# A change to a kernel

A Trainium2 kernel in raw Bass for eight cores. Each change is traced through the code before it is run; then its result is given, and at the end why.

## The inputs

From the reference program:

~~~python
kernel_name = 'mk_audio_tower_d1_tok_audfeat1024_r4_edd173'
~~~

The reference program's inputs, by name, type and shape, before any split over the cores:

~~~text
x: float32 [128, 250, 256]
L0_tok_w: float32 [256, 256]
L0_attn_time_maa_x: float32 [256]
L0_attn_time_maa_wkvrg: float32 [5, 256]
L0_attn_tm_w1: float32 [256, 160]
L0_attn_tm_w2: float32 [5, 32, 256]
L0_attn_time_decay: float32 [256]
L0_attn_td_w1: float32 [256, 64]
L0_attn_td_w2: float32 [64, 256]
L0_attn_time_faaaa: float32 [16, 16]
L0_attn_Wr: float32 [256, 256]
L0_attn_Wk: float32 [256, 256]
L0_attn_Wv: float32 [256, 256]
L0_attn_Wg: float32 [256, 256]
L0_attn_Wo: float32 [256, 256]
L0_attn_ln_w: float32 [256]
L0_attn_ln_b: float32 [256]
L0_ffn_combine_weights: float32 [2048, 8]
L0_ffn_top_idx: int32 [512, 8]
L0_ffn_W1: float32 [8, 256, 1024]
L0_ffn_b1: float32 [8, 1024]
L0_ffn_W2: float32 [8, 1024, 256]
L0_ffn_b2: float32 [8, 256]
~~~

## The kernel

This version passes the check below. Parts that the changes do not touch are left out, as marked.

~~~python
from contextlib import ExitStack
import concourse.bass as bass
from concourse import mybir
F32 = mybir.dt.float32
I32 = mybir.dt.int32
BF16 = mybir.dt.bfloat16
ALU = mybir.AluOpType
ACT = mybir.ActivationFunctionType
AX_X = mybir.AxisListType.X
P = 128
C = 256
NC = C // P
T = 125
B = 128
NCORES = 8
BL = B // NCORES
EPS = 1e-5
SIZES = (4, 4, 4, 4)
NG = len(SIZES)
assert sum(SIZES) == BL
STARTS = tuple(sum(SIZES[:g]) * T for g in range(NG))
GB = max(SIZES)
GT = GB * T
K = 16
HEADS = P // K
LORA = 32
NMIX = 5
DW = 64
UNITS = NC * K
BATCH = 4
BATCHES = UNITS // BATCH
QUAD = 32
VREP_RING, RING, RS_RING = 4, 4, 10
PADS, MADE = 3, 6
E, CAP, FF, NTOK = 8, 512, 1024, 2048
NF = FF // P
TPE = CAP // P
NQ = E * NF
HID_RING, H_BANKS = 4, 2
EARLY = 5
MOE = "moe"
MSEQ = -(-NTOK // T)
MFULL = MSEQ // NCORES
MT = MFULL * T + NTOK - (MSEQ - 1) * T
MTILES = -(-MT // P)
PLACES = 104
PASSES = -(-MT // PLACES)
assert PLACES <= P
assert MSEQ == NCORES * MFULL + 1 and MT <= STARTS[NG - 2]
COL = {"maa_x": 0, "maa": NC, "decay": NC * 6, "u": NC * 7, "ln_w": NC * 8, "ln_b": NC * 9}
NPAR = NC * 10
AHEAD_SLOT = {"tok0": 17, "tok1": 18, "mean": 21, "var": 25}
AHEAD_STEP = {"diff": 10, "gate": 20, "cent": 23, "xn": 28, "sx": 28, "xxx": 30}
SOONER = {1: 8}
FRONT_SLOT = {"m": 0, "m4": 1, "td": 6, "ww0": 8, "ww1": 8, "k0": 10, "k1": 11, "v0": 13, "v1": 14, "r0": 15, "r1": 16,
              "g0": 22, "g1": 23,
              **{f"delta{f}{c}": (3, 5, 7, 9, 12)[f] for f in range(NMIX) for c in range(NC)}}
RUK_SLOT = {"ruk0": 24, "ruk1": 26}
SCAN_SLOT = {"var0": 27}
TAIL_SLOT = {"var1": 9, "out0": 18, "out1": 20}
TAKE_0, TAKE_1 = 23, 7
YLAG = 5
FRONT_BANKS, TAIL_BANKS = 5, 1
NORM_WALK, FIRST_STEP_WALK, STEP_LAG = NG, NG + 1, -2
NORM_SLOT = {"mean": 2, "var": 7, "turn0": 14, "turn1": 15, "turn2": 16}
GATHER_AT, TAKE_STEP, SCATTER_AT, LISTS_STEP = 1, 2, 4, 1
MATCH_STEP = 5
LAYER_LAG = 2
STEPS, STEP_SLOTS = 1, 1
def walks():
    def at(g):
        return g if 0 <= g < NG else None
    return [(at(s + 1), at(s), at(s - 1), at(s - 2)) for s in range(-1, NG + 3)]
def steps_of(n, u):
    at = (n - FIRST_STEP_WALK) * UNITS + u - STEP_LAG
    return [q for q in range(at * STEPS // STEP_SLOTS, (at + 1) * STEPS // STEP_SLOTS) if 0 <= q < NQ]
def ahead_at(step, g):
    return (AHEAD_SLOT | AHEAD_STEP)[step] - SOONER.get(g, 0)
def pe_uses(kind):
    uses = []
# ... lines 81 to 88 left out
    if kind == "tail":
        for n in range(len(walks())):
            for u in range(UNITS):
                for q in steps_of(n, u):
                    e, step = divmod(q, NF)
# ... lines 94 to 101 left out
FRONT_TURN = {(use, g): n for n, (_, _, use, g) in enumerate(pe_uses("front"))}
TAIL_TURN = {(use, g): n for n, (_, _, use, g) in enumerate(pe_uses("tail"))}
def value_of(u):
    return u % BATCH * (K // BATCH) + u % K // BATCH
def lora_rows(f):
    first = f * LORA if f < NMIX - 1 else (f - 1) * LORA
    return slice(first, first + LORA)
def wait(eng, sem, value):
    if value > 0:
        eng.wait_ge(sem, value)
def tower(nc, d):
    with ExitStack() as ctx:
        def sb(name, shape, dt=F32):
            return ctx.enter_context(nc.sbuf_tensor(name, shape, dt))
        def ps(name):
            return ctx.enter_context(nc.psum_tensor(name, [P, 512], F32))
        def sem(name):
            return ctx.enter_context(nc.semaphore(name))
# ... lines 120 to 132 left out
        ahead_buf = sb("ahead_buf", [P, 6 * NC * GT])
        def ahead_part(first, chunks):
            return ahead_buf[:, first * GT:(first + chunks) * GT].rearrange("p (c n) -> p c n", n=GT)
        x_in = ahead_part(0, 2 * NC)
# ... lines 137 to 142 left out
        xn = sb("xn", [P, NC, GB, T + 1])
        sx = sb("sx", [P, NC, GT])
        m_buf = sb("m_buf", [P, 3 * GT])
# ... lines 146 to 148 left out
        w_s = sb("w_s", [P, 2, NC, GB, T])
        k_s = sb("k_s", [P, 2, NC, GT])
        r_s = sb("r_s", [P, 2, NC, GB, T])
        v_f = sb("v_f", [P, 2, NC, GT])
        gate = sb("gate", [P, 2, NC, GT])
        y_now = sb("y_now", [P, 2, NC, GT])
        vrep = sb("vrep", [P, VREP_RING, GT])
# ... lines 156 to 161 left out
        slots = sb("slots", [P, P])
        slot_col = sb("slot_col", [P, 1])
        b1 = sb("b1", [P, E, NF])
        b2 = sb("b2", [E, C])
        h_moe = sb("h_moe", [P, NC, MT])
        idx = sb("idx", [P, E * TPE], I32)
        idx_f = sb("idx_f", [P, E * TPE])
        row_of = sb("row_of", [P, E, E], BF16)
        pos8 = sb("pos8", [E, MT])
        scale8 = sb("scale8", [E, MT])
        pos_t = sb("pos_t", [P, MTILES, E])
        most8 = sb("most8", [E, 1])
        most = sb("most", [1, 1])
        overflow = sb("overflow", [1, 1], I32)
        x_rows = sb("x_rows", [P, MTILES, C])
        flat_f = x_f[:].rearrange("p f c n -> p (f c n)")
        same = flat_f[:, 0:E * TPE * MT // 2].bitcast(BF16).rearrange("p (t n) -> p t n", n=MT)
        flat_gate = gate[:].rearrange("p a c n -> p (a c n)")
        ids = flat_gate[:, 0:MT]
        own_w, present, places, ones8 = (flat_gate[0:E, (n + 1) * MT:(n + 2) * MT] for n in range(4))
        w2 = ahead_buf[:, 0:2 * NF * C].rearrange("p (s n c) -> p s n c", s=2, n=NF)
        moe_cent, moe_sq, moe_xn = (ahead_buf[:, 2 * NF * C + n * NC * MT:2 * NF * C + (n + 1) * NC * MT]
                                    .rearrange("p (c n) -> p c n", n=MT) for n in range(3))
        scale_wide, pos_wide = (t.rearrange("p s n -> p (s n)").rearrange("p (s n) -> p s n", s=2)
                                for t in (moe_cent, moe_sq))
        w1 = flat_f[:, 0:2 * NC * FF].rearrange("p (s c f) -> p s c f", s=2, c=NC)
        hid = flat_f[:, 2 * NC * FF:2 * NC * FF + HID_RING * PLACES].rearrange("p (s n) -> p s n", s=HID_RING)
        x_got = m_buf[:, 0:2 * NC * PLACES].rearrange("p (s n) -> p s n", s=2)
        o_rows = m_buf[:, 2 * C:4 * C].rearrange("p (s n) -> p s n", s=2)
        pick = sx[:].rearrange("p c n -> p (c n)")[:, 0:2 * MTILES * PLACES] \
            .rearrange("p (s j n) -> p s j n", s=2, j=MTILES)
        spread = xn[:].rearrange("p c b t -> p (c b t)")[:, 0:2 * MT].rearrange("p (s n) -> p s n", s=2)
        front_bank = [ps(f"front{n}") for n in range(FRONT_BANKS)]
        tail_bank = [ps(f"tail{n}") for n in range(TAIL_BANKS)]
        y_ps = ps("y_ps")
        kv = ps("kv")
        h_banks, o_bank, sum_banks = front_bank[0:H_BANKS], front_bank[2], front_bank[3:5]
        params_ready = sem("params_ready")
        lists_ready = sem("lists_ready")
        biases_ready = sem("biases_ready")
        picks_made = sem("picks_made")
        same_ready = sem("same_ready")
        counted = sem("counted")
        count_step = sem("count_step")
        pos_ready = sem("pos_ready")
        turned = sem("turned")
        turned_read = sem("turned_read")
        flag_ready = sem("flag_ready")
        moe_squared = sem("moe_squared")
# ... lines 211 to 215 left out
        h_filled = sem("h_filled")
        hid_ready = sem("hid_ready")
        hid_used = sem("hid_used")
        o_ready = sem("o_ready")
        lists_wide = [sem(f"lists_wide{n}") for n in range(2)]
        spread_made = sem("spread_made")
        outputs_padded = sem("outputs_padded")
        scattered = sem("scattered")
        places_moved = sem("places_moved")
        moe_summed = sem("moe_summed")
# ... lines 226 to 232 left out
        w_v_ready = sem("w_v_ready")
        front_filled = [sem(f"front_filled{n}") for n in range(FRONT_BANKS)]
        front_read = [sem(f"front_read{n}") for n in range(FRONT_BANKS)]
        tail_filled = [sem(f"tail_filled{n}") for n in range(TAIL_BANKS)]
        tail_read = [sem(f"tail_read{n}") for n in range(TAIL_BANKS)]
        x_loaded = sem("x_loaded")
        diff_ready = sem("diff_ready")
        gated = sem("gated")
        h_ready = sem("h_ready")
        res_ready = sem("res_ready")
        squared = sem("squared")
        rstd_ready = sem("rstd_ready")
        xn_ready = sem("xn_ready")
        sx_ready = sem("sx_ready")
        xxx_ready = sem("xxx_ready")
        xf_ready = sem("xf_ready")
        xw_ready = sem("xw_ready")
        decay_ready = sem("decay_ready")
        r_copied = sem("r_copied")
        vrep_loaded = [sem(f"vrep_loaded{n}") for n in range(VREP_RING)]
        kv_ready = sem("kv_ready")
        v_stored = [[sem(f"v_stored{n}{c}") for c in range(NC)] for n in range(2)]
        scanned = sem("scanned")
        rs_ready = sem("rs_ready")
        y_part = sem("y_part")
        y_read = sem("y_read")
        y_squared = sem("y_squared")
        yrstd_ready = sem("yrstd_ready")
        yn_ready = sem("yn_ready")
        affine_ready = sem("affine_ready")
        z_ready = sem("z_ready")
        stored = sem("stored")
        x_dram = d["x"].rearrange("a (c p) n -> p (a c) n", p=P)
        out_dram = d["out"].rearrange("(c p) n -> p c n", p=P)
        def place(use, g):
            if (use, g) in FRONT_TURN:
                turn, n = divmod(FRONT_TURN[use, g], FRONT_BANKS)
                return front_bank[n], turn, front_filled[n], front_read[n]
            turn, n = divmod(TAIL_TURN[use, g], TAIL_BANKS)
            return tail_bank[n], turn, tail_filled[n], tail_read[n]
        def bank_of(use, g):
            return place(use, g)[0]
        def read_sem(use, g):
            return place(use, g)[3]
        def free(eng, use, g):
            _, turn, _, read = place(use, g)
            wait(eng, read, turn)
        def filled(eng, use, g):
            _, turn, fill, _ = place(use, g)
            wait(eng, fill, turn + 1)
        def was_read(eng, use, g):
            _, turn, _, read = place(use, g)
            wait(eng, read, turn + 1)
        def cols(g):
            return MT if g == MOE else SIZES[g] * T
        def by_seq(ap):
            return ap.rearrange("p (b t) -> p b t", t=T)
        def moe_cols(g):
            return min(max(MT - STARTS[g], 0), cols(g))
        def stores(count):
            return sum(moe_cols(g) < cols(g) for g in range(max(count, 0)))
        w1_dram = d["W1"].rearrange("e (c p) f -> e p c f", p=P)
        w2_dram = d["W2"].rearrange("e (n p) c -> e p n c", p=P)
        def rows_of(j):
            return min(P, MT - j * P)
        def load_w1(eng, e):
            eng.dma_start(w1[:, e % 2], w1_dram[e % E]).then_inc(w_loaded[e % 2], 16)
        def load_w2(eng, e):
            eng.dma_start(w2[:, e % 2], w2_dram[e % E]).then_inc(w_loaded[e % 2], 16)
        def load_lists(eng, e):
            for wide, source in ((scale_wide, scale8), (pos_wide, pos8)):
                eng.dma_start(wide[:, e % 2, :],
                              source[e % E:e % E + 1, :].unsqueeze(1).to_broadcast([1, P, MT])) \
                    .then_inc(lists_wide[e % 2], 16)
        def if_overflow(engine):
            engine.wait_ge(flag_ready, 1)
            return engine.If(engine.value_load(overflow[0:1, 0:1], min_val=0, max_val=1) > 0)
        block = ctx.enter_context(nc.Block())
        def each_slot(eng_slot):
            for n, stages in enumerate(walks()):
                for u in range(UNITS):
                    eng_slot(n, u, *stages)
        def load_x(eng, g):
            eng.dma_start(x_in[:, :, 0:cols(g)], x_dram[:, :, STARTS[g]:STARTS[g] + cols(g)]).then_inc(x_loaded, 16)
        def load_square(eng, tile, name, done):
            eng.dma_start(tile[:], d[name].rearrange("(c p) n -> p c n", p=P)).then_inc(done, 16)
        SMALL = 1 + NMIX + 2 + 4
        def make_diff(engine, g):
            engine.tensor_tensor(diff[:, :, 0:cols(g)], x_in[:, 0:NC, 0:cols(g)], x_in[:, NC:2 * NC, 0:cols(g)],
                                 ALU.subtract).then_inc(diff_ready, 1)
        def make_sx(engine, g):
            for c in range(NC):
                last = engine.tensor_tensor(by_seq(sx[:, c, 0:cols(g)]), xn[:, c, 0:SIZES[g], 0:T],
                                            xn[:, c, 0:SIZES[g], 1:T + 1], ALU.subtract)
            last.then_inc(sx_ready, 1)
        @block.sync
        def _(sp):
# ... lines 330 to 342 left out
            sp.dma_start(slots[:], d["slots"]).then_inc(biases_ready, 16)
            sp.dma_start(slot_col[:], d["slot_col"]).then_inc(biases_ready, 16)
            sp.dma_start(b1[:], d["b1"].rearrange("p (e n) -> p e n", e=E)).then_inc(biases_ready, 16)
            sp.dma_start(b2[:], d["b2"]).then_inc(biases_ready, 16)
            def spread_values(u, g):
                c, v = u // K, value_of(u)
                if u % K == 0:
                    sp.wait_ge(v_stored[g % 2][c], 16 * (g // 2 + 1))
                wait(sp, kv_ready, g * UNITS + u - VREP_RING + 1)
                rows = d["v_rows"][g % 2, c, v * HEADS:(v + 1) * HEADS, 0:cols(g)]
                sp.dma_start(vrep[:, u % VREP_RING, 0:cols(g)], rows.unsqueeze(0).to_broadcast([K, HEADS, cols(g)])) \
                    .then_inc(vrep_loaded[u % VREP_RING], 16)
            def slot(n, u, ahead, front, scan, tail):
                if scan is not None:
                    spread_values(u, scan)
                if n == NORM_WALK and u == 8:
                    sp.wait_ge(xn_ready, NG)
                    sp.wait_ge(res_ready, NG)
                    filled(sp, "m4", NG - 1)
                    for e in range(2):
# ... lines 363 to 379 left out
            sp.wait_ge(moe_summed, NC)
            sp.dma_start(out_dram[:, :, 0:MT], h_moe[:]).then_inc(moe_stored, 16)
            sp.wait_ge(moe_stored, 16)
        @block.tensor
        def _(pe):
            pe.wait_ge(made, MADE)
            pe.wait_ge(tok_ready, 16)
            def dense(use, g, weights, moving):
                bank, _, fill, _ = place(use, g)
                free(pe, use, g)
                for i in range(NC):
                    last = nc.tensor.matmul(bank[:, 0:cols(g)], weights(i), moving(i)[:, 0:cols(g)],
                                            start=(i == 0), stop=(i == NC - 1))
                last.then_inc(fill, 1)
            def single(use, g, weights, moving):
                bank, _, fill, _ = place(use, g)
                free(pe, use, g)
                nc.tensor.matmul(bank[:, 0:cols(g)], weights, moving[:, 0:cols(g)], start=True, stop=True) \
                    .then_inc(fill, 1)
            def choose_rows():
                pe.wait_ge(picks_made, E + 1)
                for t in range(E * TPE):
                    if t % TPE == 0:
                        pe.wait_ge(same_ready, t // TPE + 1)
                    last = nc.tensor.matmul(y_ps[0:E, 0:MT], row_of[:, t // TPE, :], same[:, t, :],
                                            start=(t == 0), stop=(t == E * TPE - 1))
                last.then_inc(counted, 1)
            def turn_places():
                pe.wait_ge(pos_ready, 1)
                for j in range(MTILES):
                    rows = slice(j * P, j * P + rows_of(j))
                    nc.tensor.transpose(y_ps[0:rows_of(j), j * E:(j + 1) * E], pos8[:, rows], ident[0:E, 0:E])
                at = MTILES * E
                nc.tensor.transpose(y_ps[0:1, at:at + E], most8[:], ident[0:E, 0:E]).then_inc(turned, 1)
            def norm_use(use, g):
                bank, _, fill, _ = place(use, g)
# ... lines 416 to 421 left out
                elif use == "var":
                    pe.wait_ge(moe_squared, 1)
                    dense(use, g, lambda i: mean_w[:], lambda i: moe_sq[:, i, :])
                else:
                    j = int(use[-1])
                    pe.wait_ge(moe_xn_ready, 1)
                    free(pe, use, g)
                    for i in range(NC):
                        last = nc.tensor.transpose(bank[0:rows_of(j), i * P:(i + 1) * P],
                                                   moe_xn[:, i, j * P:j * P + rows_of(j)], ident[:])
                    last.then_inc(fill, 1)
            def gather(e):
                pe.wait_ge(pick_ready, e + 1)
                if e == 0:
                    for j in range(MTILES):
                        was_read(pe, f"turn{j}", MOE)
                bank, _, fill, _ = place(f"gather{e}", MOE)
                free(pe, f"gather{e}", MOE)
                for i in range(NC):
                    for j in range(MTILES):
                        last = nc.tensor.matmul(bank[:, i * PLACES:(i + 1) * PLACES], x_rows[:, j, i * P:(i + 1) * P],
                                                pick[:, e % 2, j, :], start=(j == 0), stop=(j == MTILES - 1))
                last.then_inc(fill, 1)
            def first_layer(q):
                e, n = divmod(q, NF)
                if n == 0:
                    pe.wait_ge(w_loaded[e % 2], 32 * (e // 2 + 1))
                    was_read(pe, f"gather{e}", MOE)
                wait(pe, hid_ready, q - H_BANKS + 1)
                for i in range(NC):
                    last = nc.tensor.matmul(h_banks[q % H_BANKS][:, 0:PLACES], w1[:, e % 2, i, n * P:(n + 1) * P],
                                            x_got[:, e % 2, i * PLACES:(i + 1) * PLACES],
                                            start=(i == 0), stop=(i == NC - 1))
                last.then_inc(h_filled, 1)
            def second_layer(q):
                e, n = divmod(q, NF)
                pe.wait_ge(hid_ready, q + 1)
                if n == 0:
                    wait(pe, o_ready, e)
                nc.tensor.matmul(o_bank[0:PLACES, 0:C], hid[:, q % HID_RING, :], w2[:, e % 2, n, :],
                                 start=(n == 0), stop=(n == NF - 1)).then_inc(hid_used, 1)
            def scatter(e):
                if e == 0:
                    pe.wait_ge(biases_ready, 16 * 4)
                    for c in range(NC):
                        nc.tensor.matmul(sum_banks[c][:, 0:MT], b2[:, c * P:(c + 1) * P], scale8[:], start=True,
                                         stop=False, skip_group_check=True)
                pe.wait_ge(o_ready, e + 1)
                pe.wait_ge(spread_made, e + 1)
                for c in range(NC):
                    last = nc.tensor.matmul(sum_banks[c][:, 0:MT], o_rows[:, e % 2, c * P:(c + 1) * P],
                                            spread[:, e % 2, :], start=False, stop=True, skip_group_check=True)
                last.then_inc(scattered, 1)
            def expert_step(q):
                e, n = divmod(q, NF)
                if q == 0:
                    gather(0)
                first_layer(q)
                if n == GATHER_AT and e + 1 < E:
                    gather(e + 1)
                if q >= LAYER_LAG:
                    second_layer(q - LAYER_LAG)
                if n == SCATTER_AT and e > 0:
                    scatter(e - 1)
                if q == NQ - 1:
                    for late in range(NQ - LAYER_LAG, NQ):
                        second_layer(late)
                    scatter(e)
            def front_use(use, g):
                chunk = int(use[-1]) if use[-1].isdigit() else 0
                out = slice(chunk * P, (chunk + 1) * P)
                if use in ("tok0", "tok1"):
                    wait(pe, diff_ready, g + 1)
                    dense(use, g, lambda i: w_tok[:, i, out], lambda i: diff[:, i, :])
                elif use == "mean":
                    wait(pe, h_ready, g + 1)
                    dense(use, g, lambda i: mean_w[:], lambda i: h2[:, i, :])
# ... lines 499 to 501 left out
                elif use in ("m", "m4"):
                    if g == 0 and use == "m":
                        pe.wait_ge(small_ready, 16 * SMALL)
                    wait(pe, xxx_ready, (g + 1) * NC)
                    first = 0 if use == "m" else LORA
                    dense(use, g, lambda i: tm_w1[:, i, first:first + P], lambda i: sq_xxx[:, i, :])
                elif use.startswith("delta"):
                    f = int(use[-2])
                    was_read(pe, "m" if f < NMIX - 1 else "m4", g)
                    single(use, g, tm_w2[:, f, out], m_a if f < NMIX - 1 else m_b)
                elif use == "td":
                    wait(pe, xw_ready, g + 1)
# ... lines 514 to 525 left out
            def tail_use(use, g):
                c = int(use[-1])
                if use in ("ruk0", "ruk1"):
                    was_read(pe, f"r{c}", g)
                    single(use, g, head_u[:, c, :], rk[:, c, :])
                elif use in ("var0", "var1"):
                    wait(pe, y_squared, g * NC + c + 1)
                    single(use, g, head_mean[:], y_sq[:, c, :])
                else:
                    wait(pe, z_ready, g * NC + NC)
                    dense(use, g, lambda i: w_o[:, i, c * P:(c + 1) * P], lambda i: y[:, g % 2, i, :])
            def sum_keys(b, g):
                c, j = divmod(b, K // BATCH)
                wait(pe, rs_ready, g * UNITS + (b + 1) * BATCH)
                if j == 0:
                    wait(pe, y_read, g * NC + c)
                for q in range(BATCH):
                    u = b * BATCH + q
                    last = nc.tensor.matmul(y_ps[q * QUAD:(q + 1) * QUAD, 0:cols(g)], value_sum[:, j, :],
                                            rs[:, (g * UNITS + u) % RS_RING, 0:cols(g)], start=(j == 0),
                                            stop=(j == K // BATCH - 1))
                last.then_inc(y_part, 1)
# ... lines 548 to 579 left out
        def _(dve):
# ... lines 581 to 588 left out
            nc.vector.memset(state[:, :, 0:1], 0.0).then_inc(made, 1)
            nc.vector.memset(xn[:, :, :, 0:1], 0.0).then_inc(made, 1)
            def set_up():
                dve.wait_ge(small_ready, 16 * SMALL)
# ... lines 593 to 604 left out
                last.then_inc(w_v_ready, 1)
            def compare_lists(first, last_expert):
                if first == 0:
                    dve.wait_ge(lists_ready, 16 * 4)
                    nc.vector.tensor_copy(idx_f[:], idx[:]).then_inc(count_step, 1)
                    dve.wait_ge(count_step, 1)
                for t in range(first * TPE, last_expert * TPE):
                    last = nc.vector.tensor_scalar(same[:, t, :], ids, idx_f[:, t:t + 1], None, ALU.is_equal)
                    if t % TPE == TPE - 1:
                        last.then_inc(same_ready, 1)
            def place_rows():
                dve.wait_ge(counted, 1)
                count = y_ps[0:E, 0:MT]
                nc.vector.memset(ones8, 1.0).then_inc(count_step, 1)
                nc.vector.tensor_tensor(scale8[:], count, own_w, ALU.mult).then_inc(count_step, 1)
                nc.vector.tensor_scalar(present, count, 1.0, None, ALU.min).then_inc(count_step, 1)
                dve.wait_ge(count_step, 4)
                nc.vector.tensor_tensor_scan(places, ones8, present, 0.0, ALU.mult, ALU.add).then_inc(count_step, 1)
                dve.wait_ge(count_step, 5)
                nc.vector.tensor_tensor(places, places, present, ALU.mult).then_inc(count_step, 1)
                dve.wait_ge(count_step, 6)
                nc.vector.tensor_reduce(most8[:], places, AX_X, ALU.max)
                nc.vector.tensor_scalar(pos8[:], places, -1.0, None, ALU.add).then_inc(pos_ready, 1)
            def take_places():
                nc.vector.memset(pos_t[:], -1.0).then_inc(turned_read, 1)
                dve.wait_ge(turned, 1)
                dve.wait_ge(turned_read, 1)
                for j in range(MTILES):
                    rows = rows_of(j)
                    nc.vector.tensor_copy(pos_t[0:rows, j, :], y_ps[0:rows, j * E:(j + 1) * E])
                at = MTILES * E
                nc.vector.tensor_reduce(most[:], y_ps[0:1, at:at + E], AX_X, ALU.max).then_inc(turned_read, 1)
                dve.wait_ge(turned_read, 2)
                nc.vector.tensor_scalar(overflow[:], most[:], float(PLACES), None, ALU.is_gt).then_inc(flag_ready, 1)
            def make_pick(e):
                if e >= 2:
                    filled(dve, f"gather{e - 2}", MOE)
                for j in range(MTILES):
                    last = nc.vector.tensor_scalar(pick[:, e % 2, j, :], slots[:, 0:PLACES],
                                                   pos_t[:, j, e % E:e % E + 1], None,
                                                   ALU.is_equal)
                last.then_inc(pick_ready, 1)
            def make_spread(e):
                dve.wait_ge(lists_wide[e % 2], 32 * (e // 2 + 1))
                wait(dve, scattered, e - 1)
                nc.vector.scalar_tensor_tensor(spread[:, e % 2, :], pos_wide[:, e % 2, :], slot_col[:],
                                               scale_wide[:, e % 2, :], ALU.is_equal, ALU.mult) \
                    .then_inc(spread_made, 1)
            def expert_step(q):
                e, n = divmod(q, NF)
                if n == MATCH_STEP:
                    make_spread(e)
                    if e + 2 < E:
                        make_pick(e + 2)
            def multiply(u, g):
                c = u // K
                if u == 0:
                    was_read(dve, "k0", g)
                    was_read(dve, "k1", g)
                count = g * UNITS + u
                wait(dve, vrep_loaded[u % VREP_RING], 16 * (count // VREP_RING + 1))
                wait(dve, scanned, count)
                nc.vector.tensor_tensor(kv[:, 0:cols(g)], vrep[:, u % VREP_RING, 0:cols(g)],
                                        k_s[:, g % 2, c, 0:cols(g)], ALU.mult).then_inc(kv_ready, 1)
            def scan_unit(u, g):
                if u == 0:
                    wait(dve, decay_ready, g * NC + NC)
                wait(dve, kv_ready, g * UNITS + u + 1)
                wait(dve, rs_ready, g * UNITS + u + 1 - RING)
                w = w_s[:, g % 2, u // K, 0:SIZES[g]].rearrange("p b t -> p (b t)")
                nc.vector.tensor_tensor_scan(state[:, u % RING, 1:cols(g) + 1], w,
                                             kv[:, 0:cols(g)],
                                             0.0, ALU.mult, ALU.add).then_inc(scanned, 1)
            def take_y(c, g):
                wait(dve, y_part, g * BATCHES + (c + 1) * (K // BATCH))
                if g > 1:
                    filled(dve, "out1", g - 2)
                nc.vector.tensor_tensor(y[:, g % 2, c, 0:cols(g)], y_ps[:, 0:cols(g)], y_now[:, g % 2, c, 0:cols(g)],
                                        ALU.add).then_inc(y_read, 1)
            def normalise(c, g):
                wait(dve, yrstd_ready, g * NC + c + 1)
                nc.vector.tensor_tensor(y[:, g % 2, c, 0:cols(g)], y[:, g % 2, c, 0:cols(g)], y_sq[:, c, 0:cols(g)],
                                        ALU.mult).then_inc(yn_ready, 1)
            def slot(n, u, ahead, front, scan, tail):
                if u == 0 and front == 0:
# ... lines 690 to 700 left out
                if n == NORM_WALK and u == NORM_SLOT["mean"] + 2:
                    filled(dve, "mean", MOE)
                    filled(dve, "m4", NG - 1)
                    mean = bank_of("mean", MOE)[:, 0:MT].unsqueeze(1).to_broadcast([P, NC, MT])
                    nc.vector.tensor_tensor(moe_cent, h_moe[:], mean, ALU.subtract).then_inc(read_sem("mean", MOE), 1)
                if n == NORM_WALK and u == 12:
                    dve.wait_ge(moe_rstd_ready, 1)
                    for i in range(NC):
                        last = nc.vector.tensor_tensor(moe_xn[:, i, :], moe_cent[:, i, :], rstd[:, 0:MT], ALU.mult)
                    last.then_inc(moe_xn_ready, 1)
                if n == NORM_WALK and u == FRONT_SLOT["delta40"] + 12:
                    dve.wait_ge(biases_ready, 16 * 4)
                    for e in range(2):
                        make_pick(e)
                if n == FIRST_STEP_WALK and u == 0:
                    filled(dve, "ruk1", NG - 1)
                    nc.vector.memset(o_rows[P - QUAD:, :, :], 0.0).then_inc(outputs_padded, 1)
                for q in steps_of(n, u):
                    expert_step(q)
                if scan is not None:
                    multiply(u, scan)
                    scan_unit(u, scan)
                if scan is not None:
                    if u == TAKE_0:
                        take_y(0, scan)
                    if u == SCAN_SLOT["var0"] + 3:
                        normalise(0, scan)
                if tail is not None:
                    g = tail
# ... lines 730 to 733 left out
                    for c in range(NC):
                        if u == (3, TAIL_SLOT["var1"] + 6)[c]:
                            wait(dve, affine_ready, g * NC + c + 1)
                            was_read(dve, f"g{c}", g)
                            nc.vector.tensor_tensor(y[:, g % 2, c, 0:cols(g)], y[:, g % 2, c, 0:cols(g)],
                                                    gate[:, g % 2, c, 0:cols(g)], ALU.mult).then_inc(z_ready, 1)
                    for c in range(NC):
                        use = f"out{c}"
                        if u == TAIL_SLOT[use] + 1:
                            filled(dve, use, g)
                            wait(dve, res_ready, g + 1)
                            first = moe_cols(g)
                            if first:
                                last = nc.vector.tensor_tensor(
# ... lines 748 to 754 left out
                if front is not None:
# ... lines 756 to 775 left out
                    for c in range(NC):
# ... lines 777 to 783 left out
                        if u == RUK_SLOT[f"ruk{c}"] + 1:
# ... lines 785 to 787 left out
                            nc.vector.tensor_tensor(y_now[:, g % 2, c, 0:cols(g)], bank_of(use, g)[:, 0:cols(g)],
                                                    v_f[:, g % 2, c, 0:cols(g)], ALU.mult).then_inc(read_sem(use, g), 1)
                if ahead is not None:
                    g = ahead
                    if u == ahead_at("gate", g):
                        was_read(dve, "tok0", g)
                        was_read(dve, "tok1", g)
                        nc.vector.scalar_tensor_tensor(th[:, :, 0:cols(g)], th[:, :, 0:cols(g)], 1.0,
                                                       diff[:, :, 0:cols(g)], ALU.add, ALU.mult).then_inc(gated, 1)
                        wait(dve, gated, g + 1)
                        wait(dve, res_ready, g)
                        nc.vector.scalar_tensor_tensor(h2[:, :, 0:cols(g)], x_in[:, NC:2 * NC, 0:cols(g)], 2.0,
                                                       th[:, :, 0:cols(g)], ALU.mult, ALU.add).then_inc(h_ready, 1)
                    if u == ahead_at("cent", g):
                        filled(dve, "mean", g)
# ... lines 803 to 825 left out
            with if_overflow(nc.vector):
                for e in range(E, PASSES * E):
# ... lines 828 to 835 left out
                    make_spread(e)
                dve.wait_ge(scattered, PASSES * E)
            dve.wait_ge(scattered, E)
            for c in range(NC):
                nc.vector.tensor_tensor(h_moe[:, c, :], h_moe[:, c, :], sum_banks[c][:, 0:MT], ALU.add) \
                    .then_inc(moe_summed, 1)
        @block.gpsimd
        def _(pool):
# ... lines 844 to 849 left out
            def read_state(u, g):
                wait(pool, scanned, g * UNITS + u + 1)
                if u == 0:
                    wait(pool, r_copied, g * NC + NC)
                wait(pool, y_part, (g * UNITS + u - RS_RING) // BATCH + 1)
                r = r_s[:, g % 2, u // K, 0:SIZES[g]].rearrange("p b t -> p (b t)")
                nc.gpsimd.tensor_tensor(rs[:, (g * UNITS + u) % RS_RING, 0:cols(g)], r,
                                        state[:, u % RING, 0:cols(g)], ALU.mult) \
                    .then_inc(rs_ready, 1)
            def slot(n, u, ahead, front, scan, tail):
# ... lines 860 to 872 left out
                if front is not None:
                    g = front
                    for f in range(1, NMIX):
                        if u == FRONT_SLOT[f"delta{f}0"] + 2:
                            was_read(pool, f"delta{f}0", g)
                            was_read(pool, f"delta{f}1", g)
                            for c in range(NC):
                                last = nc.gpsimd.tensor_tensor(by_seq(x_f[:, f, c, 0:cols(g)]),
                                                               by_seq(x_f[:, f, c, 0:cols(g)]),
                                                               xn[:, c, 0:SIZES[g], 1:T + 1], ALU.add)
                            last.then_inc(xf_ready, 1)
            each_slot(slot)
        @block.scalar
        def _(act):
            def tanh_tables():
                nc.scalar.preload_act_table_set("silu_and_others")
# ... lines 889 to 893 left out
            act.dma_start(head_to_value[:], d["head_to_value"]).then_inc(small_ready, 16)
            act.dma_start(value_sum[:], d["value_sum"].rearrange("p (j m) -> p j m", m=QUAD)).then_inc(small_ready, 16)
            load_square(act, w_g, "Wg", big_ready)
            load_square(act, w_o, "Wo", big_ready)
            def exp_tables():
                nc.scalar.preload_act_table_set("natural_log_exp_and_others")
            act.wait_ge(made, MADE)
            def column(name, c):
                return params[:, COL[name] + c:COL[name] + c + 1]
            def inverse_root(out, use, g, eps, done, tables=False):
                if tables:
                    exp_tables()
                filled(act, use, g)
                nc.scalar.activation(out, bank_of(use, g)[:, 0:cols(g)], ACT.Ln, bias=eps[:]).then_inc(read_sem(use, g), 1)
                was_read(act, use, g)
                nc.scalar.activation(out, out, ACT.Exp, scale=-0.5).then_inc(done, 1)
            def square(c, g):
                wait(act, y_read, g * NC + c + 1)
                wait(act, yn_ready, (g - 1) * NC + c + 1)
                nc.scalar.activation(y_sq[:, c, 0:cols(g)], y[:, g % 2, c, 0:cols(g)], ACT.Square).then_inc(y_squared, 1)
            def take_rows(e):
                use = f"gather{e}"
                filled(act, use, MOE)
                if e >= 2:
                    act.wait_ge(h_filled, (e - 1) * NF)
                nc.scalar.copy(x_got[:, e % 2, :], bank_of(use, MOE)[:, 0:NC * PLACES]).then_inc(read_sem(use, MOE), 1)
            def take_outputs(e):
                act.wait_ge(hid_used, (e + 1) * NF)
                act.wait_ge(outputs_padded, 1)
                wait(act, scattered, e - 1)
                nc.scalar.copy(o_rows[0:PLACES, e % 2, :], o_bank[0:PLACES, 0:C]).then_inc(o_ready, 1)
            def gelu(q):
                e, n = divmod(q, NF)
                act.wait_ge(h_filled, q + 1)
                wait(act, hid_used, q - HID_RING + 1)
                nc.scalar.activation(hid[:, q % HID_RING, :], h_banks[q % H_BANKS][:, 0:PLACES], ACT.Gelu_apprx_tanh,
                                     bias=b1[:, e % E, n:n + 1]).then_inc(hid_ready, 1)
            def expert_step(q):
                e, n = divmod(q, NF)
                if q == 0:
                    act.wait_ge(biases_ready, 16 * 4)
                    take_rows(0)
                if n == TAKE_STEP and e > 0:
                    take_outputs(e - 1)
                gelu(q)
                if n == GATHER_AT + 1 and e + 1 < E:
                    take_rows(e + 1)
                if n == 0 and 0 < e < E - 1:
                    load_w1(act, e + 1)
                if n == TAKE_STEP and 0 < e < E - 1:
                    load_w2(act, e + 1)
                if q == NQ - 1:
                    take_outputs(e)
            def slot(n, u, ahead, front, scan, tail):
                if n == NORM_WALK and u == NORM_SLOT["mean"] + 3:
                    was_read(act, "mean", MOE)
                    nc.scalar.activation(moe_sq, moe_cent, ACT.Square).then_inc(moe_squared, 1)
                if n == NORM_WALK and u == 10:
                    inverse_root(rstd[:, 0:MT], "var", MOE, eps1, moe_rstd_ready)
                if n == NORM_WALK:
                    for j in range(MTILES):
                        use = f"turn{j}"
                        if u == NORM_SLOT[use] + 2:
                            act.wait_ge(rows_zeroed, 1)
                            filled(act, use, MOE)
                            nc.scalar.copy(x_rows[0:rows_of(j), j, :], bank_of(use, MOE)[0:rows_of(j), 0:C]) \
                                .then_inc(read_sem(use, MOE), 1)
                if n < FIRST_STEP_WALK:
                    exp_at = FRONT_SLOT["g1"] + 2 - SOONER.get(ahead, 0)
                    tanh_at = exp_at + 2 if ahead in SOONER else UNITS - 1
                    if (front is not None and u == FRONT_SLOT["td"] + 2) or u == exp_at:
                        exp_tables()
                    if (front is not None and u == FRONT_SLOT["ww0"] + 3) or u == tanh_at:
                        tanh_tables()
                if scan is not None:
                    g = scan
                    if u == TAKE_0:
                        square(0, g)
                    if u == SCAN_SLOT["var0"] + (n < FIRST_STEP_WALK):
                        inverse_root(y_sq[:, 0, 0:cols(g)], "var0", g, eps1, yrstd_ready,
                                     n >= FIRST_STEP_WALK)
                if tail is not None:
                    g = tail
                    if u == TAKE_1:
                        square(1, g)
                    if u == TAIL_SLOT["var1"] + (n < FIRST_STEP_WALK):
                        inverse_root(y_sq[:, 1, 0:cols(g)], "var1", g, eps1, yrstd_ready,
                                     n >= FIRST_STEP_WALK)
                    for c in range(NC):
# ... lines 983 to 986 left out
                    if u == TAIL_SLOT["out1"] + 3 and moe_cols(g) < cols(g):
                        was_read(act, "out0", g)
                        was_read(act, "out1", g)
                        first = moe_cols(g)
                        act.dma_start(out_dram[:, :, STARTS[g] + first:STARTS[g] + cols(g)],
                                      h_res[:, g % 3, :, first:cols(g)]).then_inc(stored, 16)
                for q in steps_of(n, u):
                    expert_step(q)
                if front is not None:
# ... lines 996 to 1001 left out
                    if u == FRONT_SLOT["ww0"] + 1:
                        wait(act, scanned, (g - 1) * UNITS)
                        for c in range(NC):
                            use = f"ww{c}"
# ... lines 1006 to 1013 left out
                    for c in range(NC):
                        use = f"k{c}"
                        if u == FRONT_SLOT[use] + 1:
                            wait(act, kv_ready, (g - 1) * UNITS)
                            filled(act, use, g)
                            nc.scalar.copy(k_s[:, g % 2, c, 0:cols(g)], bank_of(use, g)[:, 0:cols(g)]) \
                                .then_inc(read_sem(use, g), 1)
                        use = f"v{c}"
                        if u == FRONT_SLOT[use] + 1:
                            filled(act, use, g)
                            nc.scalar.copy(v_f[:, g % 2, c, 0:cols(g)], bank_of(use, g)[:, 0:cols(g)]) \
                                .then_inc(read_sem(use, g), 1)
                            wait(act, kv_ready, (g - 1) * UNITS)
                            was_read(act, use, g)
                            act.dma_start(d["v_rows"][g % 2, c, :, 0:cols(g)], v_f[:, g % 2, c, 0:cols(g)]) \
                                .then_inc(v_stored[g % 2][c], 16)
                        use = f"r{c}"
                        if u == FRONT_SLOT[use] + 1:
                            wait(act, rs_ready, (g - 1) * UNITS)
                            filled(act, use, g)
                            nc.scalar.copy(r_s[:, g % 2, c, 0:SIZES[g], 1:T],
# ... lines 1035 to 1063 left out
            with if_overflow(nc.scalar):
                for e in range(E, PASSES * E):
# ... lines 1066 to 1073 left out
                    take_outputs(e)
            act.wait_ge(stored, 16 * stores(NG))
def core_sequences():
    rest = list(range(MSEQ, B))
    cores = []
    for j in range(NCORES):
        own = list(range(j * MFULL, (j + 1) * MFULL)) + ([MSEQ - 1] if j == 0 else [])
        cores.append(own + [rest.pop(0) for _ in range(BL - len(own))])
    return cores
def kernel(**inputs):
# ... lines 1084 to 1086 left out
    def get(name):
        return np.asarray(inputs[name])
    def columns(a):
        return a.reshape(-1, P).T
# ... lines 1091 to 1133 left out
    d = {name[3:]: nc.dram_tensor(name, a.shape, mybir.dt.from_np(a.dtype), kind="ExternalInput").ap()
         for name, a in in_maps[0].items()}
    d["v_rows"] = nc.dram_tensor("v_rows", (2, NC, P, GT), F32, kind="Internal").ap()
    d["out"] = nc.dram_tensor("out", (C, BL * T), F32, kind="ExternalOutput").ap()
# ... lines 1138 to 1144 left out
~~~

## The check

Each version is built for the chip and then run in the instruction-level simulator with its race detector on. The run must end, and the outputs must be finite and agree with the reference within bounds. A version can fail by a data race, a semaphore race, a deadlock, NaN or inf, wrong values, a read of memory that it has not written, or a refusal by the build. The simulator fills memory that was never written with NaN and refuses most reads of bytes that still belong to an earlier tile.

## Change 1, to the kernel above

~~~diff
--- before.py
+++ after.py
@@ -36,7 +36,7 @@
 NF = FF // P
 TPE = CAP // P
 NQ = E * NF
-HID_RING, H_BANKS = 4, 2
+HID_RING, H_BANKS = 4, 3
 EARLY = 5
 MOE = "moe"
 MSEQ = -(-NTOK // T)
@@ -60,10 +60,11 @@
 TAIL_SLOT = {"var1": 9, "out0": 18, "out1": 20}
 TAKE_0, TAKE_1 = 23, 7
 YLAG = 5
-FRONT_BANKS, TAIL_BANKS = 5, 1
+FRONT_BANKS, TAIL_BANKS = 4, 1
 NORM_WALK, FIRST_STEP_WALK, STEP_LAG = NG, NG + 1, -2
 NORM_SLOT = {"mean": 2, "var": 7, "turn0": 14, "turn1": 15, "turn2": 16}
 GATHER_AT, TAKE_STEP, SCATTER_AT, LISTS_STEP = 1, 2, 4, 1
+FIRST_SCATTER = E // 2
 MATCH_STEP = 5
 LAYER_LAG = 2
 STEPS, STEP_SLOTS = 1, 1
@@ -186,16 +187,23 @@
                                 for t in (moe_cent, moe_sq))
         w1 = flat_f[:, 0:2 * NC * FF].rearrange("p (s c f) -> p s c f", s=2, c=NC)
         hid = flat_f[:, 2 * NC * FF:2 * NC * FF + HID_RING * PLACES].rearrange("p (s n) -> p s n", s=HID_RING)
+        free_w, free_k, free_v = (t[:, 0].rearrange("p c n -> p (c n)")
+                                  for t in (w_s[:].rearrange("p a c b t -> p a c (b t)"), k_s, v_f))
+        o_rows = [part[:, n * C:(n + 1) * C] for part, first, last in ((m_buf, 2, 5), (free_w, 0, 3), (free_v, 0, 2))
+                  for n in range(first, last)]
         x_got = m_buf[:, 0:2 * NC * PLACES].rearrange("p (s n) -> p s n", s=2)
-        o_rows = m_buf[:, 2 * C:4 * C].rearrange("p (s n) -> p s n", s=2)
         pick = sx[:].rearrange("p c n -> p (c n)")[:, 0:2 * MTILES * PLACES] \
             .rearrange("p (s j n) -> p s j n", s=2, j=MTILES)
-        spread = xn[:].rearrange("p c b t -> p (c b t)")[:, 0:2 * MT].rearrange("p (s n) -> p s n", s=2)
+        flat_xn, flat_sx = xn[:].rearrange("p c b t -> p (c b t)"), sx[:].rearrange("p c n -> p (c n)")
+        spread = [part[:, at:at + MT] for part, at in ([(flat_xn, n * MT) for n in range(3)]
+                                                       + [(free_k, n * MT) for n in range(3)]
+                                                       + [(free_v, 2 * C), (flat_sx, 2 * MTILES * PLACES)])]
         front_bank = [ps(f"front{n}") for n in range(FRONT_BANKS)]
         tail_bank = [ps(f"tail{n}") for n in range(TAIL_BANKS)]
         y_ps = ps("y_ps")
         kv = ps("kv")
-        h_banks, o_bank, sum_banks = front_bank[0:H_BANKS], front_bank[2], front_bank[3:5]
+        k_ps = ps("k_ps")
+        h_banks, o_bank, sum_banks = front_bank[0:H_BANKS], front_bank[3], (kv, k_ps)
         params_ready = sem("params_ready")
         lists_ready = sem("lists_ready")
         biases_ready = sem("biases_ready")
@@ -251,6 +259,7 @@
         r_copied = sem("r_copied")
         vrep_loaded = [sem(f"vrep_loaded{n}") for n in range(VREP_RING)]
         kv_ready = sem("kv_ready")
+        k_placed = sem("k_placed")
         v_stored = [[sem(f"v_stored{n}{c}") for c in range(NC)] for n in range(2)]
         scanned = sem("scanned")
         rs_ready = sem("rs_ready")
@@ -463,14 +472,15 @@
             def scatter(e):
                 if e == 0:
                     pe.wait_ge(biases_ready, 16 * 4)
+                    pe.wait_ge(scanned, NG * UNITS)
                     for c in range(NC):
                         nc.tensor.matmul(sum_banks[c][:, 0:MT], b2[:, c * P:(c + 1) * P], scale8[:], start=True,
                                          stop=False, skip_group_check=True)
                 pe.wait_ge(o_ready, e + 1)
                 pe.wait_ge(spread_made, e + 1)
                 for c in range(NC):
-                    last = nc.tensor.matmul(sum_banks[c][:, 0:MT], o_rows[:, e % 2, c * P:(c + 1) * P],
-                                            spread[:, e % 2, :], start=False, stop=True, skip_group_check=True)
+                    last = nc.tensor.matmul(sum_banks[c][:, 0:MT], o_rows[e % E][:, c * P:(c + 1) * P],
+                                            spread[e % E], start=False, stop=True, skip_group_check=True)
                 last.then_inc(scattered, 1)
             def expert_step(q):
                 e, n = divmod(q, NF)
@@ -481,8 +491,10 @@
                     gather(e + 1)
                 if q >= LAYER_LAG:
                     second_layer(q - LAYER_LAG)
-                if n == SCATTER_AT and e > 0:
+                if n == SCATTER_AT and e > FIRST_SCATTER:
                     scatter(e - 1)
+                if n % 2 == 0 and e == FIRST_SCATTER:
+                    scatter(n // 2)
                 if q == NQ - 1:
                     for late in range(NQ - LAYER_LAG, NQ):
                         second_layer(late)
@@ -646,8 +658,8 @@
                 last.then_inc(pick_ready, 1)
             def make_spread(e):
                 dve.wait_ge(lists_wide[e % 2], 32 * (e // 2 + 1))
-                wait(dve, scattered, e - 1)
-                nc.vector.scalar_tensor_tensor(spread[:, e % 2, :], pos_wide[:, e % 2, :], slot_col[:],
+                wait(dve, scattered, e - E + 1)
+                nc.vector.scalar_tensor_tensor(spread[e % E], pos_wide[:, e % 2, :], slot_col[:],
                                                scale_wide[:, e % 2, :], ALU.is_equal, ALU.mult) \
                     .then_inc(spread_made, 1)
             def expert_step(q):
@@ -664,8 +676,13 @@
                 count = g * UNITS + u
                 wait(dve, vrep_loaded[u % VREP_RING], 16 * (count // VREP_RING + 1))
                 wait(dve, scanned, count)
-                nc.vector.tensor_tensor(kv[:, 0:cols(g)], vrep[:, u % VREP_RING, 0:cols(g)],
-                                        k_s[:, g % 2, c, 0:cols(g)], ALU.mult).then_inc(kv_ready, 1)
+                if u % K == 0:
+                    keys = k_s[:, g % 2, c, 0:cols(g)]
+                else:
+                    wait(dve, k_placed, g * NC + c + 1)
+                    keys = k_ps[:, 0:cols(g)]
+                nc.vector.tensor_tensor(kv[:, 0:cols(g)], vrep[:, u % VREP_RING, 0:cols(g)], keys, ALU.mult) \
+                    .then_inc(kv_ready, 1)
             def scan_unit(u, g):
                 if u == 0:
                     wait(dve, decay_ready, g * NC + NC)
@@ -714,7 +731,9 @@
                         make_pick(e)
                 if n == FIRST_STEP_WALK and u == 0:
                     filled(dve, "ruk1", NG - 1)
-                    nc.vector.memset(o_rows[P - QUAD:, :, :], 0.0).then_inc(outputs_padded, 1)
+                    dve.wait_ge(scanned, (NG - 1) * UNITS)
+                    for rows in o_rows:
+                        nc.vector.memset(rows[P - QUAD:, :], 0.0).then_inc(outputs_padded, 1)
                 for q in steps_of(n, u):
                     expert_step(q)
                 if scan is not None:
@@ -907,6 +926,10 @@
                 nc.scalar.activation(out, bank_of(use, g)[:, 0:cols(g)], ACT.Ln, bias=eps[:]).then_inc(read_sem(use, g), 1)
                 was_read(act, use, g)
                 nc.scalar.activation(out, out, ACT.Exp, scale=-0.5).then_inc(done, 1)
+            def place_keys(c, g):
+                was_read(act, f"k{c}", g)
+                wait(act, kv_ready, g * UNITS + c * K)
+                nc.scalar.copy(k_ps[:, 0:cols(g)], k_s[:, g % 2, c, 0:cols(g)]).then_inc(k_placed, 1)
             def square(c, g):
                 wait(act, y_read, g * NC + c + 1)
                 wait(act, yn_ready, (g - 1) * NC + c + 1)
@@ -919,9 +942,9 @@
                 nc.scalar.copy(x_got[:, e % 2, :], bank_of(use, MOE)[:, 0:NC * PLACES]).then_inc(read_sem(use, MOE), 1)
             def take_outputs(e):
                 act.wait_ge(hid_used, (e + 1) * NF)
-                act.wait_ge(outputs_padded, 1)
-                wait(act, scattered, e - 1)
-                nc.scalar.copy(o_rows[0:PLACES, e % 2, :], o_bank[0:PLACES, 0:C]).then_inc(o_ready, 1)
+                act.wait_ge(outputs_padded, E)
+                wait(act, scattered, e - E + 1)
+                nc.scalar.copy(o_rows[e % E][0:PLACES, :], o_bank[0:PLACES, 0:C]).then_inc(o_ready, 1)
             def gelu(q):
                 e, n = divmod(q, NF)
                 act.wait_ge(h_filled, q + 1)
@@ -967,6 +990,8 @@
                         tanh_tables()
                 if scan is not None:
                     g = scan
+                    if u % K == 0:
+                        place_keys(u // K, g)
                     if u == TAKE_0:
                         square(0, g)
                     if u == SCAN_SLOT["var0"] + (n < FIRST_STEP_WALK):
~~~

### Trace

1. The hunks, in order.
   - `H_BANKS` goes from 2 to 3.
   - `FRONT_BANKS` goes from 5 to 4, and `FIRST_SCATTER` = 4 is new.
   - `o_rows` becomes eight pieces: three in `m_buf`, three in `w_s[:,0]`, two in `v_f[:,0]`.
   - `spread` becomes eight pieces: three in `xn`, three in `k_s[:,0]`, one in `v_f[:,0]`, one in `sx`.
   - PSUM tensor `k_ps` is new. `o_bank` is front bank 3 and `sum_banks` is `(kv, k_ps)`.
   - Semaphore `k_placed` is new.
   - `scatter(0)` waits on `scanned`, and scatters 0 to 3 now all run in expert 4.
   - `make_spread` and `take_outputs` wait for `scattered` >= e-7.
   - `multiply` reads keys from `k_ps`, except on units 0 and 16.
   - The padding becomes eight memsets.
   - `place_keys` is added on the scalar queue.

2. PSUM space. 4 front + 1 tail + `y_ps` + `kv` + `k_ps` = 8 tensors of [P,512] F32, 2 KiB each. The Trainium skill's PSUM page gives 8 banks of 2 KiB, so they fit exactly.

3. Sizes. MSEQ = 17, MFULL = 2, MT = 250+48 = 298, MTILES = 3, GT = 500.
   - `m_buf` pieces 2..4 end at 1280 of 1500; `x_got` ends at 416, below 512.
   - `free_w` ends at 768 of 1000.
   - `free_v`: rows end at 512, and the spread covers 512..810 of 1000.
   - `free_k` ends at 894 of 1000, and `flat_xn` at 894 of 1008.
   - `flat_sx`: picks end at 624, and the spread at 922 of 1000.
   - The pieces do not overlap, and there are 3+3+2 = 8 of each.

4. Timing. `steps_of` gives q = (n-5)*32+u+2. So q=0 falls at (4,30), q=32 at (5,30) and q=63 at (6,29). Scan 2 runs in walk 4 and scan 3 in walk 5.

5. Are the parity-0 halves free when padded? At (5,0), `dve.wait_ge(scanned, (NG - 1) * UNITS)` waits for 96, so scans 0..2 are complete. That covers `w_s[:,0]`. The ACT read of `k_s[:,0]` in `place_keys` is covered because the multiplies waited on `k_placed`. The DMA that read `v_f[:,0]` precedes `v_stored`, then the `vrep` load, then the multiply. No group 4 rewrites the halves. This closes on the `scanned` wait.

6. Padding count. Each of eight memsets increments `outputs_padded`, and `take_outputs` waits for E = 8. Rows 96..127 become zero, then ACT writes rows 0..103. ACT cannot overtake, and `scatter` reads written rows in all 128 partitions.

7. `place_keys`, first trip g=0, c=0. `was_read(act, "k0", 0)` holds until the copy into `k_s` has completed. `kv_ready` 0 needs no wait, because no unit has yet read `k_ps`. For c=1 it waits for 16, so units 0..15 have finished reading. Unit 16 reads `k_s`; unit 17 waits for `k_placed` 2. For g=3, c=1 the waits are 112 and 8. Reads and writes of the new bank alternate with a wait each way, so there is no collision.

8. Operand legality. `multiply` takes `vrep` from SBUF and `k_ps` from PSUM and writes F32 to `kv`. The skill's PSUM page allows at most one VectorE tensor input from PSUM; there is one. The scan reads `w` from SBUF and `kv` from PSUM, also one. The ACT write to PSUM is F32.

9. Can `place_keys` deadlock? ACT at slot 16 needs DVE's multiply of slot 15. The printed DVE waits of slots 0..15 concern ACT work of the same or earlier slots, and unit 16 needs no `k_placed`. No cycle is visible.

10. `scatter(0)` at (5,30) waits for `scanned` 128, whose last unit is DVE slot 31, later than PE's own slot. Does slot 31 need PE slot 30 or later?
    - Unit 31 waits for `rs_ready` 124, i.e. Pool count 123.
    - That waits for `y_part` (123-10)//4+1 = 29, batch b=4 of group 3, units 16..19. With `YLAG` 5 this batch comes near slot 24.
    - Its `y_read` wait of 7 is met by `take_y(0, 3)` at slot 23.
    - DVE slot 30 runs `normalise(0, 3)`, needing var0 from slot 27.
    - DVE steps q=32 and 33 have n=0 and 1, so no spread.
    - The vrep load of unit 31 depends on `kv_ready` of earlier units.

    Everything needed precedes PE slot 30, so the wait ends.

11. Sum banks. After 128 scans, the last reads of `kv` and `k_ps` are complete, and every `k_placed` write was observed. The bias matmul with `start=True` sets the bits on 298 columns in all quadrants; later ones accumulate. DVE reads after `scattered` E.

12. Scatter order. At e=4, n=0,2,4,6 run scatters 0,1,2,3. Then e=5,6,7 at n=4 run 4,5,6, and q=63 runs 7. Scatter 3 needs `o_ready` 4, issued at ACT n=2 of e=4, and `spread_made` 4, issued at e=3. Eight increments result, and no piece is reused in the first eight. In later passes `scattered` >= e-7 protects e%8.

13. Expert banks. `first_layer(0)` waits for `was_read` of gather0. ACT reaches that copy only after its front reads of walk 4, and ScalarE is strict FIFO. DVE's front reads that the printed slots show precede its picks at slot 24. Hence banks 0..3 are free, including bank 2 at q=2 and bank 3 for `second_layer(0)`. The third bank waits `hid_ready` q-2: q=3 waits for 1, the gelu that emptied bank 0. The hid ring of 4 still has `hid_used` q-3.

14. New spread areas in `xn` and `sx`. `spread[2]` is first written at q=21 and `spread[7]` at q=61. The last Pool and DVE group 3 reads of both chunks belong to walk 4, feeding projections that ACT and DVE have consumed. `same`, `ids` and the weight areas are elsewhere.

15. Four front banks: can a use wait on a read that lies behind it? Adjacent pairs, such as ww0/ww1 at 8 read by ACT at 9 and k0 at 10, drain within four uses. For MOE "var" at slot 7, read at ACT slot 10, membership decides: in the front ring, a place ahead of delta20 would make ww1 at 8 wait on it while ACT slot 9 waits for ww1. If it sits in the tail ring, var1 at 9 waits on ACT slot 10, which is harmless. `pe_uses` is partly left out; this is not settled, and the printed lines show no cycle. Group 1's early "tok" uses have the same limit.

16. Weighing. Storage, padding, key placement and accumulation close. The riskiest new access is the bias matmul into `kv` and `k_ps`, closed by `pe.wait_ge(scanned, NG * UNITS)`. The residual risk is a ring cycle from the smaller front ring, in unprinted lines. The forecast is a pass.

Verdict before the run: it passes the check (chance of passing: 73 in 100).

### Result

The version passed the check. It also gave the right result on a Trainium2 chip.

## Why change 1 passed

A near version failed with a data race:

~~~text
PsumBankConflict: PSUM bank conflict (core 0): Activation READ(front0) and the earlier PE WRITE(front0) both use PSUM bank 0, partitions 0-31, and nothing orders them: the earlier instruction is PE instruction #333 and engine Activation is only synchronized with PE instructions through #331.
Prior Instruction I-1015 :  PE Matmult out=[dt.float32@front0_set+104:[[512, 128], [1, 104]]] in=[dt.float32@m_buf_set+104:[[1500, 128], [1, 104]], dt.float32@x_f_set+1152:[[5000, 128], [1, 128]]] start_tensor_calc=False stop_tensor_calc=True tile_size=(128, 128) tile_position=(0, 0)  update:S[h_filled]++1
[cut]
~~~

From that version to this one (the hunks that bear on the fault; 7 others are left out):

~~~diff
--- before.py
+++ after.py
@@ -37,5 +37,5 @@
 TPE = CAP // P
 NQ = E * NF
-HID_RING, H_RING = 4, 4
+HID_RING, H_BANKS = 4, 3
 EARLY = 5
 MOE = "moe"
@@ -197,7 +204,5 @@
         kv = ps("kv")
         k_ps = ps("k_ps")
-        h_bank, o_bank, sum_banks = front_bank[0], front_bank[1], front_bank[2:4]
-        def h_part(q):
-            return h_bank[:, q % H_RING * PLACES:(q % H_RING + 1) * PLACES]
+        h_banks, o_bank, sum_banks = front_bank[0:H_BANKS], front_bank[3], (kv, k_ps)
         params_ready = sem("params_ready")
         lists_ready = sem("lists_ready")
@@ -452,7 +457,7 @@
                     pe.wait_ge(w_loaded[e % 2], 32 * (e // 2 + 1))
                     was_read(pe, f"gather{e}", MOE)
-                wait(pe, hid_ready, q - H_RING + 1)
+                wait(pe, hid_ready, q - H_BANKS + 1)
                 for i in range(NC):
-                    last = nc.tensor.matmul(h_part(q), w1[:, e % 2, i, n * P:(n + 1) * P],
+                    last = nc.tensor.matmul(h_banks[q % H_BANKS][:, 0:PLACES], w1[:, e % 2, i, n * P:(n + 1) * P],
                                             x_got[:, e % 2, i * PLACES:(i + 1) * PLACES],
                                             start=(i == 0), stop=(i == NC - 1))
@@ -933,12 +943,12 @@
             def take_outputs(e):
                 act.wait_ge(hid_used, (e + 1) * NF)
-                act.wait_ge(outputs_padded, 1)
-                wait(act, scattered, e - 1)
-                nc.scalar.copy(o_rows[0:PLACES, e % 2, :], o_bank[0:PLACES, 0:C]).then_inc(o_ready, 1)
+                act.wait_ge(outputs_padded, E)
+                wait(act, scattered, e - E + 1)
+                nc.scalar.copy(o_rows[e % E][0:PLACES, :], o_bank[0:PLACES, 0:C]).then_inc(o_ready, 1)
             def gelu(q):
                 e, n = divmod(q, NF)
                 act.wait_ge(h_filled, q + 1)
                 wait(act, hid_used, q - HID_RING + 1)
-                nc.scalar.activation(hid[:, q % HID_RING, :], h_part(q), ACT.Gelu_apprx_tanh,
+                nc.scalar.activation(hid[:, q % HID_RING, :], h_banks[q % H_BANKS][:, 0:PLACES], ACT.Gelu_apprx_tanh,
                                      bias=b1[:, e % E, n:n + 1]).then_inc(hid_ready, 1)
             def expert_step(q):
~~~

The easiest place to break is the hidden-layer PSUM ring, where PE fills the next tile while ACT still reads the last. Two lines keep it right. `h_banks[q % H_BANKS][:, 0:PLACES]` gives three consecutive steps three different banks. `wait(pe, hid_ready, q - H_BANKS + 1)` holds step 3 until the gelu of step 0 has emptied bank 0.

The near version had four 104-column parts in `front_bank[0]`, with `wait(pe, hid_ready, q - H_RING + 1)`, which protects columns but not the bank. The message shows PE writing `front0_set+104` (part 1) with moving operand at `m_buf_set+104` and weights at `x_f_set+1152` = 1024+128. That is i=1, n=1 of an even expert. Activation reads front0 and is synchronized only through #331. The pair is likely `gelu(0)` against `first_layer(1)`, since `h_filled` orders the gelu only after its own fill.

The message names only the shared bank and partitions, with nothing ordering the two accesses. The deciding rule is in the Trainium skill's PSUM page: two engines on one bank and quadrant collide even at disjoint columns. The two new sum banks are kept apart from the scans by `pe.wait_ge(scanned, NG * UNITS)`, and the key bank by `k_placed` and `kv_ready`.

The trace in hindsight. The forecast was right. Step 13 decided the near version's risk: it placed q=3 behind `hid_ready` 1. Steps 7 and 11 closed the new `k_ps` and sum-bank accesses. Recounted, 298, 922, 112 and 8, 29, and q=21 and 61 all hold. Step 15 left the four-bank ring order open because `pe_uses` is partly left out; the passing run settles that no cycle occurs. Steps 10 and 13 also lean on left-out parts of the PE and ACT slots. Step 16 called the bias matmul the riskiest access, while the failing neighbour broke in the hidden ring that step 13 had closed. The trace named no second fault.

To carry over. When a change alters a ring of matmul outputs in PSUM or moves accumulators to other banks, check for each PE write that the other engine's last read of the same bank is awaited, not only its read of the same columns.
